# A change to a kernel

A Trainium2 kernel in raw Bass. Each change is traced through the code before it is run; then its result is given, and at the end why.

## The inputs

From the reference program:

~~~python
kernel_name = 'mk_xattn_ffn_d1_seqx_r4_e6dd6f'
~~~

The reference program's inputs, by name, type and shape:

~~~text
x: float32 [32, 128, 512]
ctx_2048: float32 [32, 128, 512]
mask_Bx1xSxS_fk0: float32 [32, 1, 128, 128]
L0_xattn_Wq: float32 [512, 512]
L0_xattn_Wk: float32 [512, 512]
L0_xattn_Wv: float32 [512, 512]
L0_xattn_Wo: float32 [512, 512]
L0_xattn_gate: float32 [1, 32, 1, 1]
L0_ffn_router_w: float32 [8, 512]
L0_ffn_w1: float32 [8, 704, 512]
L0_ffn_w2: float32 [8, 512, 352]
~~~

## The kernel

This version passes the check below. Parts that the changes do not touch are left out, as marked.

~~~python
from contextlib import ExitStack
import numpy as np
import concourse.bass as bass
from concourse import mybir
F32, F32R, F16 = mybir.dt.float32, mybir.dt.float32r, mybir.dt.float16
BF16, I32, U32 = mybir.dt.bfloat16, mybir.dt.int32, mybir.dt.uint32
ALU, ACT, AX = mybir.AluOpType, mybir.ActivationFunctionType, mybir.AxisListType
P = 128
NB = 32
T = NB * P
D = 512
NC_ = D // P
NH = 32
HD = D // NH
NE = 8
F = 352
FCH = [(0, 128), (128, 128), (256, 96)]
WS = 64.0
# ... lines 19 to 24 stand in the diff
SLOTS = 2 * T // P + NE - 1
TAB = 16
TERMS = ((0, 0), (0, 1), (1, 0))
class Batch:
    def __init__(self, it, off, unroll=2):
        self.it, self.off, self.unroll = it, off, unroll
        self.n = unroll * it + off
        self.par = off % 2
    def shift(self, d):
        return Batch(self.it, self.off + d, self.unroll)
    def use(self, buffers):
        return self.unroll // buffers * self.it + self.off // buffers
class Event:
    def __init__(self, sem, per=1):
        self.sem, self.per = sem, per
    def at(self, batch, k=None):
        value = self.per * batch.n + (self.per if k is None else k)
        return max(value, 0) if isinstance(value, int) else value
# ... lines 43 to 47 left out
    def at(self, batch):
        value = 16 * batch.use(len(self.sems)) + 16
        return max(value, 0) if isinstance(value, int) else value
def attention_phase(nc, ctx, dram, keep):
    def sb(name, shape, dt):
        return ctx.enter_context(nc.sbuf_tensor(name, shape, dt))
    def ps(name, shape, dt):
        return ctx.enter_context(nc.psum_tensor(name, shape, dt))
    def ev(name, per=1):
        return Event(keep["semaphores"].enter_context(nc.semaphore(name)), per)
    def ld(name, n):
        return Loaded([keep["semaphores"].enter_context(nc.semaphore(f"{name}{k}")) for k in range(n)])
    w1s, count, ident16, held = keep["w1s"], keep["count"], keep["ident16"], keep["held"]
    entry, tab = keep["entry"], keep["tab"]
    wst = keep["wst"]
    iot, slot, tiles, ends, ex, begin, valid, at, exi, ati = keep["slots"]
    wts = keep["qkv"] + [sb("w_o", [P, NC_, 2, D], F16)]
    wq, wk, wv, wo = wts
    identr = sb("identr", [P, P], F32R)
    identf = sb("identf", [P, P], F32)
# ... lines 68 to 74 stand in the diff
    xres = sb("xres", [P, 2, D], F32)
    cin = sb("cin", [P, D], F32)
    msk = sb("msk", [P, 2, P], F32)
    mskp = sb("mskp", [P, 2, 2, P], F32R)
    stat = sb("stat", [P, 2, 8], F32)
    mv = sb("mv", [P, 2, 4], F32)
    mhalf = sb("mhalf", [P, 1], F32)
    scale = sb("scale", [P, 1], F32)
    xcs = sb("xcs", [P, 2, D], F16)
    xT = sb("xT", [P, 2, NC_, P], F16)
    cT = sb("cT", [P, 2, NC_, P], F16)
    t1 = sb("t1", [P, D], F32)
    t2 = sb("t2", [P, D], F32)
    qs = sb("qs", [P, NH, 4, HD], F16)
    ks = sb("ks", [P, NH, 4, HD], F16)
    aks = sb("aks", [P, NH, 4, HD], F16)
    qz = sb("qz", [P, PAIRS, 2, P], F16)
    kk = sb("kk", [P, 2, PAIRS, P], F16)
    kst, akst = kk[:, 0], kk[:, 1]
# ... lines 94 to 100 stand in the diff
    rc = sb("rc", [P, NH, 2], F32)
    nat = sb("nat", [P, D], F32)
    oT = sb("oT", [P, 2, NC_, P], F16)
    x2 = sb("x2", [P, D], F32)
    ohs = sb("ohs", [P, 2, D], F16)
    hT = sb("hT", [P, 2, NC_, P], F16)
    rwf = sb("rwf", [P, NC_, NE], F32)
    rw = sb("rw", [P, NC_, 2, NE], F16)
    lg = sb("lg", [P, NE], F32)
    top = sb("top", [P, 8], F32)
    key = sb("key", [P, 2, NE], F32)
    lowest = sb("lowest", [P, 2], F32)
    gap = sb("gap", [P, 4], F32)
    w2nd = sb("w2nd", [P, 1], F32)
    iota8 = sb("iota8", [P, NE], F32)
    ebase = sb("ebase", [P, NE], F32)
    oh = sb("oh", [P, 2, NE], F32)
    sel = sb("sel", [P, NE], BF16)
# ... lines 119 to 126 left out
    ma = [ps(f"ma{k}", [P, 512], F32) for k in range(2)]
    md = [ps(f"md{k}", [P, 512], F32) for k in range(2)]
    sm = [bank[:, :].rearrange("p (a n) -> p a n", a=4) for bank in md]
    def half(bank):
        return bank[:, :].bitcast(F16).rearrange("p (a n) -> p a n", a=8)
    x_in, c_in, m_in, w_in = ld("x_in", 2), ld("c_in", 1), ld("m_in", 2), ld("w_in", 1)
    out_st, h2_st = ld("out_st", 1), ld("h2_st", 1)
    list_st, list_held = ev("list_st", 16 * NE), ev("list_held")
    const_in, wt_in = ld("const_in", 1), [ld(f"wt_in{k}", 1) for k in range(4)]
    pool_c, dve_c, act_c = ev("pool_c"), ev("dve_c"), ev("act_c")
    iot_d = ev("iot_d")
    wt_hi, wt_lo = ev("wt_hi"), ev("wt_lo")
    x_part = ev("x_part", 2)
    x_ve, x_rs, x_kept, x_n = (ev(n) for n in ("x_ve", "x_rs", "x_kept", "x_n"))
    x_hi, x_lo, x_tp, x_T = ev("x_hi"), ev("x_lo"), ev("x_tp"), ev("x_T")
    c_hi, c_lo, c_tp, c_T = ev("c_hi"), ev("c_lo"), ev("c_tp"), ev("c_T")
    ak_p, av_p, q_p, k_p, v_p = (ev(n) for n in ("ak_p", "av_p", "q_p", "k_p", "v_p"))
    ak_hi, ak_lo, av_v, v_v = ev("ak_hi"), ev("ak_lo"), ev("av_v"), ev("v_v")
    q_t1, q_t2, q_r, q_hi, q_lo = (ev(n) for n in ("q_t1", "q_t2", "q_r", "q_hi", "q_lo"))
    k_t1, k_t2, k_r, k_hi, k_lo = (ev(n) for n in ("k_t1", "k_t2", "k_r", "k_hi", "k_lo"))
    m_hi, m_lo = ev("m_hi"), ev("m_lo")
# ... lines 148 to 154 stand in the diff
    h_part = ev("h_part", 2)
    h_ve, h_rs, h_n, h_hi, h_lo = (ev(n) for n in ("h_ve", "h_rs", "h_n", "h_hi", "h_lo"))
    h_tp, h_T, r_p, r_lg = (ev(n) for n in ("h_tp", "h_T", "r_p", "r_lg"))
    r_pick = ev("r_pick", 10)
    r_gap, r_ex, r_weigh = ev("r_gap"), ev("r_ex"), ev("r_weigh", 4)
    r_sel, r_un, r_row = (ev(n) for n in ("r_sel", "r_un", "r_row"))
    f_p, f_c, f_pos, f_cnt, f_step = ev("f_p"), ev("f_c"), ev("f_pos"), ev("f_cnt"), ev("f_step", 4)
    block = ctx.enter_context(nc.Block())
    A0 = Batch(0, 0)
    def walk(eng, step, first, last):
        def near(b, lacks):
            step(b, *(None if d in lacks else b.shift(d) for d in (-2, -1, 1, 2)))
        first(Batch(0, 0))
        near(Batch(0, 0), (-2, -1))
        near(Batch(0, 1), (-2,))
        near(Batch(0, 2), ())
        near(Batch(0, 3), ())
        with eng.Fori(0, NB // 2 - 3) as it:
            near(Batch(it, 4), ())
            near(Batch(it, 5), ())
        near(Batch(0, NB - 2), (2,))
        near(Batch(0, NB - 1), (1, 2))
        last(Batch(0, NB - 1))
    def heads(t):
        return t[:, :].rearrange("p (h d) -> p h d", d=HD)
    def twice(t):
# ... lines 181 to 189 stand in the diff
            source = dram["x"](n)
            sp.wait_ge(x_kept.sem, x_kept.at(n.shift(-2)))
            sp.wait_ge(x_n.sem, x_n.at(n.shift(-2)))
            sp.dma_start(xin[:, n.par, :], source).then_inc(x_in.sem(n), 16)
        def load_c(n):
            source = dram["ctx"](n)
            sp.wait_ge(c_lo.sem, c_lo.at(n.shift(-1)))
            sp.dma_start(cin[:, :], source).then_inc(c_in.sem(n), 16)
        def load_m(n):
            source = dram["mask"](n)
            sp.wait_ge(m_lo.sem, m_lo.at(n.shift(-2)))
            sp.wait_ge(s_own.sem, s_own.at(n.shift(-2)))
            sp.dma_start(msk[:, n.par, :], source).then_inc(m_in.sem(n), 16)
        def load_w(n):
            source = dram["w1"](n)
            sp.wait_ge(w_lo.sem, w_lo.at(n.shift(-1)))
            sp.dma_start(wst[:, :], source).then_inc(w_in.sem(n), 16)
        def store(n):
# ... lines 208 to 213 left out
        for k, n in enumerate((0, 1, 2, 3)):
            stage = keep["stage"](n)
            sp.dma_start(stage, dram["w"][n]).then_inc(wt_in[n].sems[0], 16)
            if k == 0:
# ... lines 218 to 221 left out
                sp.dma_start(tg[:, :], dram["gate"].to_broadcast([P, NH])).then_inc(const_in.sems[0], 16)
# ... lines 223 to 242 left out
        walk(sp, step, lambda b: None, last)
        sp.wait_ge(out_st.sem(Batch(0, NB - 1)), out_st.at(Batch(0, NB - 1)))
        sp.wait_ge(h2_st.sem(Batch(0, NB - 1)), h2_st.at(Batch(0, NB - 1)))
    @block.gpsimd
    def _(pool):
        marks = [0]
        def const(ins):
            ins.then_inc(pool_c.sem, 1)
            marks[0] += 1
            pool.wait_ge(pool_c.sem, marks[0])
        const(pool.memset(mhalf[:, :], -0.5))
        const(pool.memset(held[:, 2:4], 1.0))
        const(pool.memset(scale[:, :], WS))
        const(pool.memset(identf[:, :], 1.0))
        const(pool.affine_select(out=identf[:, :], in_=identf[:, :], compare_op=ALU.is_equal, fill=0.0,
                                 base=0, pattern=[[-1, P]], channel_multiplier=1))
        const(pool.memset(vv[:, :, :, :, HD:VW], 1.0))
        const(pool.memset(qz[:, :, :, :], 0.0))
# ... lines 261 to 270 stand in the diff
        const(pool.tensor_copy(tok[:, 0:1], posi[:, 0:1]))
        const(pool.tensor_scalar(tok[:, 1:2], tok[:, 0:1], -1.0, float(T - 1), ALU.mult, ALU.add))
        const(pool.tensor_scalar(ebase[:, :], iota8[:, :], float(T), None, ALU.mult))
        const(pool.memset(count[:, :], 0.0))
        def stage_a(n):
            pool.wait_ge(x_ve.sem, x_ve.at(n))
            pool.tensor_tensor(mv[:, 0, 3:4], mv[:, 0, 2:3], mhalf[:, :], ALU.pow).then_inc(x_rs.sem, 1)
        def x_low(n):
            pool.wait_ge(x_hi.sem, x_hi.at(n))
            pool.tensor_tensor(xcs[:, 1, :], nat[:, :], xcs[:, 0, :], ALU.subtract).then_inc(x_lo.sem, 1)
        def keep_x(n):
            pool.wait_ge(x_in.sem(n), x_in.at(n))
            pool.wait_ge(x_2.sem, x_2.at(n.shift(-2)))
            one = held[:, 2:3].to_broadcast([P, D])
            pool.tensor_tensor(xres[:, n.par, :], xin[:, n.par, :], one, ALU.mult).then_inc(x_kept.sem, 1)
        def rotate(n, e1, e2, er, eh, el, high, rest):
            pool.wait_ge(e1.sem, e1.at(n))
            pool.wait_ge(e2.sem, e2.at(n))
# ... lines 289 to 291 left out
            pool.tensor_tensor(rest, twice(t1), high, ALU.subtract).then_inc(el.sem, 1)
# ... lines 293 to 308 left out
        def w_slice(n):
            pool.wait_ge(w_in.sem(n), w_in.at(n))
            by = scale[:, :].to_broadcast([P, 2 * F])
            pool.tensor_tensor(wst[:, :], wst[:, :], by, ALU.mult).then_inc(w_sc.sem, 1)
            pool.wait_ge(w_hi.sem, w_hi.at(n))
            pool.wait_ge(w_sc.sem, w_sc.at(n))
            pool.tensor_tensor(slice_of(n, 1), wst[:, :], slice_of(n, 0),
                               ALU.subtract).then_inc(w_lo.sem, 1)
        def own_out(n):
            pool.wait_ge(n_rc.sem, n_rc.at(n))
            pool.tensor_tensor(avs[:, :, 0, 0:HD], avs[:, :, 0, 0:HD],
                               rc[:, :, 0:1].to_broadcast([P, NH, HD]), ALU.mult).then_inc(n_o1.sem, 1)
# ... lines 321 to 339 left out
        def last(n):
            pool.wait_ge(w_lo.sem, w_lo.at(n))
            pool.iota(iot, pattern=[[1, SLOTS]], base=0, channel_multiplier=0).then_inc(iot_d.sem, 1)
# ... lines 343 to 349 left out
    def _(act):
# ... lines 351 to 367 left out
        def x_turned(n):
            act.wait_ge(x_tp.sem, x_tp.at(n))
            act.wait_ge(v_p.sem, v_p.at(n.shift(-1)))
            act.activation(xT[:, :, :, :].rearrange("p a c n -> p (a c) n"), half(ma[0]),
                           ACT.Copy).then_inc(x_T.sem, 1)
        def ctx_turned(n):
            act.wait_ge(c_tp.sem, c_tp.at(n))
            act.wait_ge(av_p.sem, av_p.at(n.shift(-1)))
            act.activation(cT[:, :, :, :].rearrange("p a c n -> p (a c) n"), half(ma[0]),
                           ACT.Copy).then_inc(c_T.sem, 1)
        def ak_high(n):
            act.wait_ge(ak_p.sem, ak_p.at(n))
            act.wait_ge(stk_t.sem, stk_t.at(n.shift(-1)))
            act.activation(aks[:, :, 0:4:2, :], twice(ma[1]), ACT.Copy, scale=1 / WS).then_inc(ak_hi.sem, 1)
        def adapter_values(n):
            act.wait_ge(av_p.sem, av_p.at(n))
            act.wait_ge(av_pe.sem, av_pe.at(n.shift(-2)))
            act.activation(vv[:, n.par, 1, :, 0:HD], heads(ma[1]), ACT.Copy, scale=1 / WS).then_inc(av_v.sem, 1)
        def mask_hi(n):
            act.wait_ge(m_in.sem(n), m_in.at(n))
            act.wait_ge(t_pe.sem, t_pe.at(n.shift(-2)))
# ... lines 389 to 397 left out
        def own_values(n):
            act.wait_ge(v_p.sem, v_p.at(n))
            act.wait_ge(av_pe.sem, av_pe.at(n.shift(-2)))
            act.activation(vv[:, n.par, 0, :, 0:HD], heads(ma[0]), ACT.Copy, scale=1 / WS).then_inc(v_v.sem, 1)
        def stack_out(n, g):
            act.wait_ge(t_pe.sem, t_pe.at(n.shift(-1), 2 * g + 2))
            act.wait_ge(stk_t.sem, stk_t.at(n, g + 1))
            bank, pairs = half(ma[g % 2]), slice(2 * g, 2 * g + 2)
            for j in range(2):
                r = slice(64 * j, 64 * j + 64)
                act.activation(qz[r, pairs, j, :], bank[r, 0:2], ACT.Copy)
            keys = bank[:, 2:6].rearrange("p (k a) n -> p k a n", k=2)
            act.activation(kk[:, :, pairs, :], keys, ACT.Copy).then_inc(stk_o.sem, 1)
        def exps(n, u):
            path = u % 2
            act.wait_ge(t_pe.sem, t_pe.at(n, u + 1))
            act.wait_ge(av_pe.sem, av_pe.at(n, u - 1))
            act.activation(pr[:, path, :, :], st[path][:, :, :], ACT.Exp).then_inc(p_ex.sem, 1)
# ... lines 416 to 423 left out
        def out_T(n):
            act.wait_ge(o_tp.sem, o_tp.at(n))
            act.wait_ge(o_p.sem, o_p.at(n.shift(-1)))
            act.activation(oT[:, :, :, :].rearrange("p a c n -> p (a c) n"), half(md[0]),
# ... lines 428 to 432 left out
        def h_transposed(n):
            act.wait_ge(h_tp.sem, h_tp.at(n))
            act.wait_ge(r_p.sem, r_p.at(n.shift(-1)))
            act.activation(hT[:, :, :, :].rearrange("p a c n -> p (a c) n"), half(md[0]), ACT.Copy).then_inc(h_T.sem, 1)
# ... lines 437 to 439 left out
        def step(b, c, d, n, m):
            for u in range(2 * GROUPS):
# ... lines 442 to 474 left out
        def first(n):
# ... lines 476 to 483 left out
            for g in range(GROUPS):
# ... lines 485 to 497 left out
    def _(dve):
        def ctx_lo(n):
            dve.wait_ge(c_hi.sem, c_hi.at(n))
            dve.tensor_tensor(xcs[:, 1, :], cin[:, :], xcs[:, 0, :], ALU.subtract).then_inc(c_lo.sem, 1)
        def mask_lo(n):
            dve.wait_ge(m_hi.sem, m_hi.at(n))
            dve.tensor_tensor(mskp[:, n.par, 1, :], msk[:, n.par, :], mskp[:, n.par, 0, :].bitcast(F32),
                              ALU.subtract).then_inc(m_lo.sem, 1)
        def x_low(n):
            dve.wait_ge(x_hi.sem, x_hi.at(n))
            dve.tensor_tensor(xcs[:, 1, :], nat[:, :], xcs[:, 0, :], ALU.subtract).then_inc(x_lo.sem, 1)
        def stats_x(n):
            dve.wait_ge(x_in.sem(n), x_in.at(n))
            dve.bn_stats(stat[:, 0, 0:6], xin[:, n.par, :]).then_inc(x_part.sem, 1)
            dve.wait_ge(x_part.sem, x_part.at(n, 1))
            dve.memset(held[:, 0:1], 0.0)
            dve.bn_aggr(mv[:, 0, 0:2], stat[:, 0, 0:6]).then_inc(x_part.sem, 1)
            dve.wait_ge(x_part.sem, x_part.at(n, 2))
            dve.tensor_scalar(mv[:, 0, 2:3], mv[:, 0, 1:2], EPS, None, ALU.add).then_inc(x_ve.sem, 1)
        def norm_x(n):
            dve.wait_ge(x_rs.sem, x_rs.at(n))
            dve.wait_ge(h_hi.sem, h_hi.at(n.shift(-3)))
# ... lines 520 to 526 stand in the diff
        dve.tensor_copy(ident_bf[:, :], identf[:, :]).then_inc(dve_c.sem, 1)
        for k, n in enumerate((0, 1, 2, 3)):
            if k == 0:
                stats_x(A0)
                norm_x(A0)
            if k == 1:
                x_low(A0)
                mask_lo(A0)
            dve.wait_ge(wt_hi.sem, k + 1)
            dve.scalar_tensor_tensor(out=wts[n][:, :, 1, :], in0=keep["stage"](n), scalar=WS,
                                     in1=wts[n][:, :, 0, :], op0=ALU.mult, op1=ALU.subtract).then_inc(wt_lo.sem, 1)
        dve.wait_ge(act_c.sem, 2)
        dve.scalar_tensor_tensor(out=rw[:, :, 1, :], in0=rwf[:, :, :], scalar=WS, in1=rw[:, :, 0, :],
                                 op0=ALU.mult, op1=ALU.subtract).then_inc(dve_c.sem, 1)
        dve.wait_ge(const_in.sem(A0), const_in.at(A0.shift(2)))
        def ak_low(n):
            dve.wait_ge(ak_hi.sem, ak_hi.at(n))
            for j in range(2):
                i = dve.scalar_tensor_tensor(out=aks[:, :, 2 * j + 1, :], in0=heads(ma[1]), scalar=1 / WS,
                                             in1=aks[:, :, 0, :], op0=ALU.mult, op1=ALU.subtract)
            i.then_inc(ak_lo.sem, 1)
        def rotate(n, tab, bank, proj, e1, e2, free):
            dve.wait_ge(proj.sem, proj.at(n))
            free()
            cos = rope[:, tab, :].unsqueeze(1).to_broadcast([P, NH, HD])
            dve.tensor_tensor(heads(t1), heads(bank), cos, ALU.mult).then_inc(e1.sem, 1)
            for j in range(2):
                a, z = slice(8 * j, 8 * j + 8), slice(8 - 8 * j, 16 - 8 * j)
                sin = rope[:, tab + 1, a].unsqueeze(1).to_broadcast([P, NH, HD // 2])
                i = dve.tensor_tensor(heads(t2)[:, :, a], heads(bank)[:, :, z], sin, ALU.mult)
            i.then_inc(e2.sem, 1)
        def rotate_q(n):
            def free():
                dve.wait_ge(k_lo.sem, k_lo.at(n.shift(-1)))
                dve.wait_ge(k_hi.sem, k_hi.at(n.shift(-1)))
            rotate(n, 0, ma[0], q_p, q_t1, q_t2, free)
        def rotate_k(n):
            def free():
                dve.wait_ge(q_lo.sem, q_lo.at(n))
                dve.wait_ge(q_hi.sem, q_hi.at(n))
            rotate(n, 2, ma[1], k_p, k_t1, k_t2, free)
        def maxima(n, g):
            dve.wait_ge(s_pe.sem, s_pe.at(n, g + 1))
            dve.wait_ge(s_own.sem, s_own.at(n, g))
            dve.tensor_reduce(mx[:, 1, 4 * g:4 * g + 4], sm[1][:, :, :], AX.X, ALU.max).then_inc(s_ad.sem, 1)
            for j in range(4):
                h = 4 * g + j
# ... lines 574 to 596 stand in the diff
                dve.wait_ge(n_o.sem, n_o.at(n.shift(-1)))
            dve.tensor_copy(avs[:, 8 * o:8 * o + 8, :, :], av[o % 2][:, :, :, :]).then_inc(av_s.sem, 1)
        def norm_out(n):
            dve.wait_ge(av_s.sem, av_s.at(n))
            dve.reciprocal(rc[:, :, :], avs[:, :, :, HD]).then_inc(n_rc.sem, 1)
            dve.wait_ge(n_rc.sem, n_rc.at(n))
            dve.tensor_tensor(rc[:, :, 1], rc[:, :, 1], tg[:, :], ALU.mult).then_inc(n_rg.sem, 1)
            dve.wait_ge(n_rg.sem, n_rg.at(n))
            dve.tensor_tensor(avs[:, :, 1, 0:HD], avs[:, :, 1, 0:HD],
                              rc[:, :, 1:2].to_broadcast([P, NH, HD]), ALU.mult).then_inc(n_o2.sem, 1)
        def sum_out(n, x_batch):
            if x_batch:
                dve.wait_ge(x_hi.sem, x_hi.at(x_batch))
                dve.wait_ge(x_lo.sem, x_lo.at(x_batch))
            dve.wait_ge(n_o1.sem, n_o1.at(n))
            dve.wait_ge(n_o2.sem, n_o2.at(n))
            dve.wait_ge(h_hi.sem, h_hi.at(n.shift(-1)))
            dve.wait_ge(h_lo.sem, h_lo.at(n.shift(-1)))
            dve.tensor_tensor(heads(nat), avs[:, :, 0, 0:HD], avs[:, :, 1, 0:HD], ALU.add).then_inc(n_o.sem, 1)
        def out_low(n):
            dve.wait_ge(o_hi.sem, o_hi.at(n))
            dve.tensor_tensor(ohs[:, 1, :], nat[:, :], ohs[:, 0, :], ALU.subtract).then_inc(o_lo.sem, 1)
        def residual(n):
# ... lines 620 to 622 left out
            dve.scalar_tensor_tensor(out=x2[:, :], in0=md[1][:, :], scalar=1 / WS, in1=xres[:, n.par, :],
                                     op0=ALU.mult, op1=ALU.add).then_inc(x_2.sem, 1)
# ... lines 625 to 631 left out
        def norm_h(n):
# ... lines 633 to 635 left out
            dve.tensor_scalar(nat[:, :], x2[:, :], mv[:, 1, 0:1], mv[:, 1, 3:4], ALU.subtract,
                              ALU.mult).then_inc(h_n.sem, 1)
        def h_low(n):
            dve.wait_ge(h_hi.sem, h_hi.at(n))
            dve.tensor_tensor(ohs[:, 1, :], nat[:, :], ohs[:, 0, :], ALU.subtract).then_inc(h_lo.sem, 1)
        def router_logits(n):
            dve.wait_ge(r_p.sem, r_p.at(n))
            dve.tensor_copy(lg[:, :], md[1][:, 0:NE]).then_inc(r_lg.sem, 1)
        def router_top(n):
# ... lines 645 to 648 left out
            dve.tensor_tensor(gap[:, 0:1], top[:, 1:2], top[:, 0:1], ALU.subtract).then_inc(r_gap.sem, 1)
            for k in range(2):
                dve.tensor_scalar(key[:, k, :], lg[:, :], top[:, k:k + 1], -float(NE), ALU.is_equal,
                                  ALU.mult).then_inc(r_pick.sem, 1)
# ... lines 653 to 655 left out
                if k:
                    dve.scalar_tensor_tensor(out=key[:, k, :], in0=oh[:, 0, :], scalar=2.0 * NE,
                                             in1=key[:, k, :], op0=ALU.mult, op1=ALU.add).then_inc(r_pick.sem, 1)
# ... lines 659 to 666 left out
        def router_counts(n):
            dve.wait_ge(f_p.sem, f_p.at(n))
            dve.tensor_tensor(pos[:, :], md[1][:, 0:NE], count[:, :], ALU.add).then_inc(f_c.sem, 1)
            dve.wait_ge(f_c.sem, f_c.at(n))
            dve.tensor_tensor(count[:, :], md[1][:, NE:2 * NE], count[:, :], ALU.add).then_inc(f_cnt.sem, 1)
        def router_weights(n):
# ... lines 673 to 677 left out
            dve.tensor_tensor(w2nd[:, :], gap[:, 1:2], gap[:, 3:4], ALU.mult).then_inc(r_weigh.sem, 1)
            dve.tensor_scalar(wsel[:, :], oh[:, 0, :], gap[:, 3:4], None, ALU.mult).then_inc(r_weigh.sem, 1)
# ... lines 680 to 682 left out
            dve.tensor_copy(row[:, :, :].bitcast(I32)[:, :, 0], tok[:, 0:1].to_broadcast([P, NE]))
            dve.scalar_tensor_tensor(out=row[:, :, 1], in0=oh[:, 1, :], scalar=w2nd[:, :], in1=wsel[:, :],
                                     op0=ALU.mult, op1=ALU.add).then_inc(r_row.sem, 1)
            dve.tensor_scalar(unsel[:, :], sel[:, :], -1.0, 1.0, ALU.mult, ALU.add).then_inc(r_un.sem, 1)
            dve.wait_ge(r_un.sem, r_un.at(n))
            dve.scalar_tensor_tensor(out=pos[:, :], in0=unsel[:, :], scalar=tok[:, 1:2], in1=pos[:, :],
                                     op0=ALU.mult, op1=ALU.add).then_inc(f_step.sem, 1)
# ... lines 690 to 693 left out
            dve.tensor_tensor(key[:, :, :], oh[:, :, :], pos[:, :].unsqueeze(1).to_broadcast([P, 2, NE]),
                              ALU.mult).then_inc(f_step.sem, 1)
# ... lines 696 to 701 left out
        def step(b, c, d, n, m):
# ... lines 703 to 719 left out
            values_out(b, 0)
            if d:
                residual(d)
                norm_h(d)
                h_low(d)
            if n:
                ak_low(n)
            values_out(b, 1)
            if d:
                router_logits(d)
            if m:
                stats_x(m)
            if n:
                maxima(n, 0)
            if m:
                norm_x(m)
            if n:
                maxima(n, 1)
# ... lines 738 to 749 stand in the diff
            rotate_k(n)
            ak_low(n)
            stats_x(n.shift(1))
# ... lines 753 to 759 stand in the diff
            router_top(n.shift(-1))
            out_low(n)
            router_counts(n.shift(-1))
            router_weights(n.shift(-1))
            residual(n)
            norm_h(n)
            h_low(n)
            router_logits(n)
            router_top(n)
            router_counts(n)
            router_weights(n)
            experts_slots()
        def experts_slots():
            past = qs[:, :, :, :].rearrange("p h a n -> p (h a n)").bitcast(F32)[:, 0:SLOTS * NE]
            past2 = ks[:, :, :, :].rearrange("p h a n -> p (h a n)").bitcast(F32)[:, 0:SLOTS * NE]
            past, past2 = (t.rearrange("p (s e) -> p s e", e=NE) for t in (past, past2))
            steps = t1[:, 0:NE * (T // P)].rearrange("p (e k) -> p e k", e=NE)
            made = [0]
# ... lines 778 to 783 left out
            table(dve.tensor_scalar(steps[:, 0, :], slot[:, 0:T // P], float(P), None, ALU.mult))
            table(dve.tensor_copy(steps[:, 1:NE, :], steps[:, 0:1, :].to_broadcast([P, NE - 1, T // P])))
            table(dve.tensor_tensor(steps[:, :, :], count[:, :].unsqueeze(2).to_broadcast([P, NE, T // P]),
# ... lines 787 to 789 left out
            table(dve.tensor_tensor(past[:, :, :], ends[:, :].unsqueeze(1).to_broadcast([P, SLOTS, NE]),
                                    slot[:, :].unsqueeze(2).to_broadcast([P, SLOTS, NE]), ALU.is_le))
            table(dve.tensor_tensor(past2[:, :, :], past[:, :, :],
                                    tiles[:, :].unsqueeze(1).to_broadcast([P, SLOTS, NE]), ALU.mult))
# ... lines 794 to 796 left out
            table(dve.tensor_tensor(ex[:, :], ex[:, :], valid[:, :], ALU.mult))
            table(dve.tensor_tensor(at[:, :], slot[:, :], begin[:, :], ALU.subtract))
            table(dve.scalar_tensor_tensor(out=at[:, :], in0=ex[:, :], scalar=float(T // P), in1=at[:, :],
                                           op0=ALU.mult, op1=ALU.add))
            table(dve.tensor_copy(exi[:, :], ex[:, :]))
            table(dve.tensor_tensor(ati[:, :], at[:, :], valid[:, :], ALU.mult))
# ... lines 803 to 805 left out
    def _(pe):
        def transposes(bank, src):
            for part in range(2):
                for c in range(NC_):
                    i = pe.transpose(half(bank)[:, part * NC_ + c, :], src[:, part, c * P:(c + 1) * P], ident16[:, :])
            return i
        def project(bank, xt, w, cols=D):
            for n in range(len(TERMS) * NC_):
                (a, z), c = TERMS[n // NC_], n % NC_
                i = pe.matmul(bank[:, 0:cols], xt[:, a, c, :], w[:, c, z, :], start=(n == 0), stop=(n == 11))
# ... lines 816 to 818 left out
        def x_turn(n):
            pe.wait_ge(x_hi.sem, x_hi.at(n))
            pe.wait_ge(x_lo.sem, x_lo.at(n))
            pe.wait_ge(v_v.sem, v_v.at(n.shift(-1)))
            transposes(ma[0], xcs).then_inc(x_tp.sem, 1)
        def q(n):
            pe.wait_ge(x_T.sem, x_T.at(n))
            project(ma[0], xT, wq).then_inc(q_p.sem, 1)
        def k(n):
            pe.wait_ge(av_v.sem, av_v.at(n.shift(-1)))
            project(ma[1], xT, wk).then_inc(k_p.sem, 1)
        def ctx_turn(n):
            pe.wait_ge(c_hi.sem, c_hi.at(n))
            pe.wait_ge(c_lo.sem, c_lo.at(n))
            pe.wait_ge(q_t1.sem, q_t1.at(n))
            pe.wait_ge(q_t2.sem, q_t2.at(n))
            transposes(ma[0], xcs).then_inc(c_tp.sem, 1)
        def ak(n):
            pe.wait_ge(c_T.sem, c_T.at(n))
            pe.wait_ge(k_t1.sem, k_t1.at(n))
            pe.wait_ge(k_t2.sem, k_t2.at(n))
# ... lines 840 to 845 stand in the diff
            project(ma[1], cT, wv).then_inc(av_p.sem, 1)
        def turn_pairs(src, bank, at, p0, count):
            for p in range(count):
                pair = src[:, 2 * (p0 + p):2 * (p0 + p) + 2, :, :].rearrange("q h a d -> q (h a d)")
                i = pe.transpose(half(bank)[:, at + p, :], pair, ident16[:, :])
            return i
        def stack(n, g):
            if g == 0:
                pe.wait_ge(q_lo.sem, q_lo.at(n))
                pe.wait_ge(k_lo.sem, k_lo.at(n))
                pe.wait_ge(ak_lo.sem, ak_lo.at(n))
            if g >= 2:
                pe.wait_ge(stk_o.sem, stk_o.at(n, g - 1))
            turn_pairs(qs, ma[g % 2], 0, 2 * g, 2)
            turn_pairs(ks, ma[g % 2], 2, 2 * g, 2)
            turn_pairs(aks, ma[g % 2], 4, 2 * g, 2).then_inc(stk_t.sem, 1)
        def scores(n, g):
            pe.wait_ge(stk_o.sem, stk_o.at(n, g + 1))
            if g == 0:
                pe.wait_ge(r_lg.sem, r_lg.at(n.shift(-2)))
            for path, keys, used in ((1, akst, s_ad), (0, kst, s_own)):
                pe.wait_ge(used.sem, used.at(n, g))
                for j in range(4):
                    h = 4 * g + j
# ... lines 870 to 885 stand in the diff
                pe.wait_ge(p_ex.sem, p_ex.at(n, u - 1))
            bank, keys = st[path], (kst, akst)[path]
            for j in range(2):
                p = 2 * g + j
                pe.matmul(bank[:, 2 * j:2 * j + 2, :], keys[:, p, :], qz[:, p, :, :], start=(j == 0), stop=False,
                          skip_group_check=True)
            if path == 0:
                for part in range(2):
                    pe.matmul(bank[:, :, :], mskp[:, n.par, part, :],
                              identr[:, :].unsqueeze(1).to_broadcast([P, 4, P]), start=False, stop=False,
# ... lines 896 to 902 stand in the diff
            g, path = u // 2, u % 2
            pe.wait_ge(p_ex.sem, p_ex.at(n, u + 1))
            if u == 0:
                pe.wait_ge(av_v.sem, av_v.at(n))
                pe.wait_ge(v_v.sem, v_v.at(n))
            if u % 4 == 0:
                pe.wait_ge(av_s.sem, av_s.at(n, u // 4 - 1))
            for j in range(4):
                h = 4 * g + j
                i = pe.matmul(av[g // 2 % 2][:, h % 8, path, :], pr[:, path, j, :], vv[:, n.par, path, h, :],
                              start=True, stop=True)
            i.then_inc(av_pe.sem, 1)
        def out_turn(n):
            pe.wait_ge(o_hi.sem, o_hi.at(n))
            pe.wait_ge(o_lo.sem, o_lo.at(n))
            transposes(md[0], ohs).then_inc(o_tp.sem, 1)
        def out_project(n):
            pe.wait_ge(o_T.sem, o_T.at(n))
            pe.wait_ge(f_cnt.sem, f_cnt.at(n.shift(-1)))
            pe.wait_ge(f_c.sem, f_c.at(n.shift(-1)))
            project(md[1], oT, wo).then_inc(o_p.sem, 1)
        def h_turn(n):
            pe.wait_ge(h_lo.sem, h_lo.at(n))
            pe.wait_ge(h_hi.sem, h_hi.at(n))
            transposes(md[0], ohs).then_inc(h_tp.sem, 1)
        def router(n):
            pe.wait_ge(h_T.sem, h_T.at(n))
            project(md[1], hT, rw, NE).then_inc(r_p.sem, 1)
        def places(n):
            pe.wait_ge(r_sel.sem, r_sel.at(n))
            pe.matmul(md[1][:, 0:NE], tri[:, :], sel[:, :], start=True, stop=True)
            pe.matmul(md[1][:, NE:2 * NE], ones[:, :], sel[:, :], start=True, stop=True).then_inc(f_p.sem, 1)
        def step(b, c, d, n, m):
            for u in range(2 * GROUPS):
# ... lines 937 to 940 left out
                    k(n)
                    ctx_turn(n)
                if u == 2 and d:
                    out_turn(d)
                if u == 3 and c:
                    places(c)
                if u == 4 and d:
                    out_project(d)
                if u == 5 and n:
                    ak(n)
                if u == 7 and d:
                    h_turn(d)
                if u == 8 and d:
                    router(d)
                if u >= 8 and n:
                    stack(n, u - 8)
                if u >= 9 and n:
# ... lines 958 to 963 stand in the diff
                v(n)
                avp(n)
# ... lines 966 to 972 stand in the diff
            wait_weight(1)
            q(n)
            wait_weight(2)
            k(n)
            ctx_turn(n)
            ak(n)
            stack(n, 0)
            for g in range(GROUPS):
# ... lines 981 to 992 stand in the diff
            out_project(n)
            h_turn(n)
            router(n)
            places(n)
        walk(pe, step, first, last)
def expert_phase(nc, ctx, dram, keep):
    def sb(name, shape, dt):
        return ctx.enter_context(nc.sbuf_tensor(name, shape, dt))
    def ps(name, shape, dt):
        return ctx.enter_context(nc.psum_tensor(name, shape, dt))
    def sem(name):
        return keep["semaphores"].enter_context(nc.semaphore(name))
    def ev(name, per=1):
        return Event(sem(name), per)
    w1s, count, ident16, held = keep["w1s"], keep["count"], keep["ident16"], keep["held"]
    entry, tab = keep["entry"], keep["tab"]
    iot, slot, tiles, ends, ex, begin, valid, at, exi, ati = keep["slots"]
# ... lines 1010 to 1022 left out
    shift = sb("shift", [P, NE - 1], F32)
# ... lines 1024 to 1031 left out
    py = ps("py", [P, 8, P], F16)
    y2 = [ps(f"y2_{k}", [P, 512], F32) for k in range(2)]
    w2_in = keep["w2_in"]
    w2_hi, w2_lo = ev("w2_hi"), ev("w2_lo")
# ... lines 1036 to 1038 left out
    gather_held = ev("gather_held")
    kept_in = ev("kept_in", 16)
    x2_in, o_st = (Loaded([sem(f"{n}{k}") for k in range(LB)]) for n in ("x2_in", "o_st"))
    res_in = [Event(sem(f"res_in{k}"), 32) for k in range(LB)]
    i_cp, res_held, sum_1, sum_2 = ev("i_cp"), ev("res_held"), ev("sum_1"), ev("sum_2")
    w_row, g_tp, g_T, gate_p, up_p, g_silu, y_a, y_hi, y_lo, y_tp, y_T, y_p, y_o = (
        ev(n) for n in ("w_row", "g_tp", "g_T", "gate_p", "up_p", "g_silu", "y_a", "y_hi", "y_lo", "y_tp",
# ... lines 1046 to 1073 left out
    def _(sp):
# ... lines 1075 to 1088 left out
        def step(s, is_first, is_last):
# ... lines 1090 to 1096 left out
            for k in range(2):
                if isinstance(s.n, int) and s.n == LB + k:
                    some = slice(k * (NB // LB // 2), (k + 1) * (NB // LB // 2))
# ... lines 1100 to 1178 left out
    def _(dve):
# ... lines 1180 to 1184 left out
        for e in range(NE):
            dve.wait_ge(w2_hi.sem, w2_hi.at(Batch(0, 0), 2 * e + 2))
            dve.scalar_tensor_tensor(out=w2s[:, e, 0:2, 1, :], in0=w2f[e % LB][:, 0:2, :], scalar=WS,
                                     in1=w2s[:, e, 0:2, 0, :], op0=ALU.mult, op1=ALU.subtract).then_inc(w2_lo.sem, 1)
            dve.scalar_tensor_tensor(out=w2s[0:96, e, 2, 1, :], in0=w2f[e % LB][0:96, 2, :], scalar=WS,
                                     in1=w2s[0:96, e, 2, 0, :], op0=ALU.mult, op1=ALU.subtract).then_inc(w2_lo.sem, 1)
        def result_rows():
            table(dve.tensor_scalar(last_of[:, :], slot[:, 1:NE], float(T), None, ALU.mult))
            table(dve.tensor_scalar(shift[:, :], tiles[:, 0:NE - 1], float(P), -float(T), ALU.mult, ALU.add))
            entries = entry[:, :, :].rearrange("p b k -> p (b k)")
            table(dve.tensor_tensor(beyond[:, :, :], entries.unsqueeze(2).to_broadcast([P, 2 * NB, NE - 1]),
                                    last_of[:, :].unsqueeze(1).to_broadcast([P, 2 * NB, NE - 1]), ALU.is_ge))
            table(dve.tensor_tensor(beyond[:, :, :], beyond[:, :, :],
                                    shift[:, :].unsqueeze(1).to_broadcast([P, 2 * NB, NE - 1]), ALU.mult))
# ... lines 1199 to 1201 left out
        def step(s, is_first, is_last):
            dve.wait_ge(l_in.sem(s), l_in.at(s))
            dve.wait_ge(y_o.sem, y_o.at(s.shift(-2)))
            dve.scalar_tensor_tensor(out=wrow[:, s.par:s.par + 1], in0=lrow[:, s.off % LB, 1:2],
                                     scalar=1 / (WS * YS), in1=valid[:, bass.ds(s.n, 1)],
                                     op0=ALU.mult, op1=ALU.mult).then_inc(w_row.sem, 1)
# ... lines 1208 to 1211 left out
            dve.scalar_tensor_tensor(out=ya[:, :], in0=y1[s.par][1][:, 0:F], scalar=YS / WS, in1=sg[:, :],
                                     op0=ALU.mult, op1=ALU.mult).then_inc(y_a.sem, 1)
            dve.wait_ge(y_hi.sem, y_hi.at(s))
            dve.tensor_tensor(yp[:, 1, :], ya[:, :], yp[:, 0, :], ALU.subtract).then_inc(y_lo.sem, 1)
            dve.wait_ge(y_tp.sem, y_tp.at(s))
            dve.wait_ge(y_p.sem, y_p.at(s.shift(-1)))
            for part in range(2):
                dve.tensor_copy(yT[:, part, 0:2, :], py[:, KF * part:KF * part + 2, :])
                i = dve.tensor_copy(yT[0:96, part, 2, :], py[0:96, KF * part + 2, :])
# ... lines 1221 to 1245 left out
    def _(pe):
        def turn_rows(s):
            pe.wait_ge(g_in.sem(s), g_in.at(s))
            pe.wait_ge(g_T.sem, g_T.at(s.shift(-1)))
            for part in range(2):
                for c in range(NC_):
                    i = pe.transpose(px[:, part * NC_ + c, :], hg[:, s.par, part, c * P:(c + 1) * P], ident16[:, :])
# ... lines 1253 to 1263 left out
        def turn_inner(s):
            pe.wait_ge(y_hi.sem, y_hi.at(s))
            pe.wait_ge(y_lo.sem, y_lo.at(s))
            for part in range(2):
                for k, (f0, fn) in enumerate(FCH):
                    i = pe.transpose(py[0:fn, KF * part + k, :], yp[:, part, f0:f0 + fn], ident16[:, :])
# ... lines 1270 to 1348 left out
def kernel(x, ctx_2048, mask_Bx1xSxS_fk0, L0_xattn_Wq, L0_xattn_Wk, L0_xattn_Wv, L0_xattn_Wo, L0_xattn_gate,
# ... lines 1350 to 1356 left out
    arrays = {
        "x": np.asarray(x), "ctx": np.asarray(ctx_2048), "mask": np.asarray(mask_Bx1xSxS_fk0).reshape(NB, P, P),
        "wq": chunks(L0_xattn_Wq), "wk": chunks(L0_xattn_Wk), "wv": chunks(L0_xattn_Wv), "wo": chunks(L0_xattn_Wo),
        "gate": np.asarray(L0_xattn_gate).reshape(1, NH), "router": chunks(np.asarray(L0_ffn_router_w).T),
# ... lines 1361 to 1371 left out
~~~

## The check

Each version is built for the chip and then run in the instruction-level simulator with its race detector on. The run must end, and the outputs must be finite and agree with the reference within bounds. A version can fail by a data race, a semaphore race, a deadlock, NaN or inf, wrong values, a read of memory that it has not written, or a refusal by the build. The simulator fills memory that was never written with NaN and refuses most reads of bytes that still belong to an earlier tile.

## Change 1, to the kernel above

~~~diff
--- before.py
+++ after.py
@@ -19,6 +19,7 @@
 YS = 16.0
 EPS = 1e-5
 PAIRS = NH // 2
+HH = NH // 2
 GROUPS = NH // 4
 VW = HD + 1
 LB = 4
@@ -68,7 +69,7 @@
     ident_bf = sb("ident_bf", [P, P], BF16)
     tri = sb("tri", [P, P], BF16)
     ones = sb("ones", [P, P], BF16)
-    hsel = sb("hsel", [3 * NH, NH], BF16)
+    hsel = sb("hsel", [3 * NH, 2, HH], BF16)
     rope = sb("rope", [P, 4, HD], F32)
     tg = sb("tg", [P, NH], F32)
     xin = sb("xin", [P, 2, D], F32)
@@ -94,7 +95,7 @@
     vv = sb("vv", [P, 2, 2, NH, VW], F32)
     mx = sb("mx", [P, 2, NH], F32)
     mr = sb("mr", [P, 2, NH], F32)
-    mp = sb("mp", [P, 2, 3, NH], BF16)
+    mp = sb("mp", [P, 2, 2, 3, HH], BF16)
     mT = sb("mT", [3 * NH, 2, P], BF16)
     pr = sb("pr", [P, 2, 4, P], F32)
     avs = sb("avs", [P, NH, 2, VW], F32)
@@ -148,7 +149,7 @@
     w_sc, w_hi, w_lo = ev("w_sc"), ev("w_hi"), ev("w_lo")
     stk_t, stk_o = ev("stk_t", GROUPS), ev("stk_o", GROUPS)
     s_pe, s_ad, s_own = ev("s_pe", GROUPS), ev("s_ad", GROUPS), ev("s_own", GROUPS)
-    m_part, mp3, mp_t, m_T = ev("m_part", 4), ev("mp3"), ev("mp_t"), ev("m_T")
+    m_part, mp3, mp_t, m_T = ev("m_part", 8), ev("mp3", 2), ev("mp_t", 2), ev("m_T", 2)
     t_pe, p_ex, av_pe, av_s = ev("t_pe", 2 * GROUPS), ev("p_ex", 2 * GROUPS), ev("av_pe", 2 * GROUPS), ev("av_s", 4)
     n_rc, n_rg, n_o1, n_o2, n_o = (ev(n) for n in ("n_rc", "n_rg", "n_o1", "n_o2", "n_o"))
     o_hi, o_lo, o_tp, o_T, o_p, x_2 = (ev(n) for n in ("o_hi", "o_lo", "o_tp", "o_T", "o_p", "x_2"))
@@ -181,9 +182,8 @@
         return heads(t).unsqueeze(2).to_broadcast([P, NH, 2, HD])
     def slice_of(n, part):
         return w1s[:, bass.ds(n.n, 1), part, :].rearrange("p a n -> p (a n)")
-    def m_bank():
-        return md[0][:, :].bitcast(BF16)[:, 0:2 * P].rearrange(
-            "p (a n) -> p a n", a=2)
+    def m_bank(k):
+        return (ma, md)[k][0][:, :].bitcast(BF16)[:, 6 * P:7 * P]
     @block.sync
     def _(sp):
         def load_x(n):
@@ -261,10 +261,12 @@
         const(pool.memset(ones[:, :], 1.0))
         const(pool.affine_select(out=tri[:, :], in_=ones[:, :], compare_op=ALU.is_gt, fill=0.0,
                                  base=0, pattern=[[1, P]], channel_multiplier=-1))
-        const(pool.memset(hsel[:, :], 0.0))
-        for part in range(3):
-            const(pool.affine_select(out=hsel[:, :], in_=hsel[:, :], compare_op=ALU.not_equal, fill=1.0,
-                                     base=-NH * part, pattern=[[-1, NH]], channel_multiplier=1))
+        const(pool.memset(hsel[:, :, :], 0.0))
+        for path in range(2):
+            for part in range(3):
+                const(pool.affine_select(out=hsel[:, path, :], in_=hsel[:, path, :], compare_op=ALU.not_equal,
+                                         fill=1.0, base=-HH * (3 * path + part), pattern=[[-1, HH]],
+                                         channel_multiplier=1))
         const(pool.iota(posi[:, 0:NE], pattern=[[1, NE]], base=0, channel_multiplier=0))
         const(pool.tensor_copy(iota8[:, :], posi[:, 0:NE]))
         const(pool.iota(posi[:, 0:1], pattern=[[1, 1]], base=0, channel_multiplier=1))
@@ -520,7 +522,7 @@
             dve.wait_ge(h_lo.sem, h_lo.at(n.shift(-3)))
             dve.tensor_scalar(nat[:, :], xin[:, n.par, :], mv[:, 0, 0:1], mv[:, 0, 3:4], ALU.subtract,
                               ALU.mult).then_inc(x_n.sem, 1)
-        pool_c_all = 20
+        pool_c_all = 23
         dve.wait_ge(pool_c.sem, pool_c_all)
         dve.tensor_copy(ident16[:, :], identf[:, :]).then_inc(dve_c.sem, 1)
         dve.tensor_copy(identr[:, :], identf[:, :]).then_inc(dve_c.sem, 1)
@@ -574,23 +576,27 @@
                 i = dve.tensor_tensor_reduce(sm[0][:, j, :], sm[0][:, j, :], msk[:, n.par, :], 1.0, -3.4028235e38,
                                              ALU.add, ALU.max, mx[:, 0, h:h + 1])
             i.then_inc(s_own.sem, 1)
-        def neg_max(n):
-            dve.wait_ge(s_own.sem, s_own.at(n))
-            dve.wait_ge(s_ad.sem, s_ad.at(n))
-            dve.wait_ge(mp_t.sem, mp_t.at(n.shift(-1)))
-            p3 = [mp[:, :, k, :] for k in range(3)]
-            dve.tensor_scalar(p3[0], mx[:, :, :], -1.0, None, ALU.mult).then_inc(m_part.sem, 1)
-            dve.wait_ge(m_part.sem, m_part.at(n, 1))
-            dve.scalar_tensor_tensor(out=mr[:, :, :], in0=mx[:, :, :], scalar=-1.0, in1=p3[0],
+        def neg_max(n, k):
+            dve.wait_ge(s_own.sem, s_own.at(n, 4 * k + 4))
+            dve.wait_ge(s_ad.sem, s_ad.at(n, 4 * k + 4))
+            dve.wait_ge(mp_t.sem, mp_t.at(n.shift(-1), k + 1))
+            half_heads = slice(HH * k, HH * k + HH)
+            m, r = mx[:, :, half_heads], mr[:, :, half_heads]
+            p3 = [mp[:, k, :, part, :] for part in range(3)]
+            dve.tensor_scalar(p3[0], m, -1.0, None, ALU.mult).then_inc(m_part.sem, 1)
+            dve.wait_ge(m_part.sem, m_part.at(n, 4 * k + 1))
+            dve.scalar_tensor_tensor(out=r, in0=m, scalar=-1.0, in1=p3[0],
                                      op0=ALU.mult, op1=ALU.subtract).then_inc(m_part.sem, 1)
-            dve.wait_ge(m_part.sem, m_part.at(n, 2))
-            dve.tensor_copy(p3[1], mr[:, :, :]).then_inc(m_part.sem, 1)
-            dve.wait_ge(m_part.sem, m_part.at(n, 3))
-            dve.tensor_tensor(mr[:, :, :], mr[:, :, :], p3[1], ALU.subtract).then_inc(m_part.sem, 1)
-            dve.wait_ge(m_part.sem, m_part.at(n, 4))
-            dve.tensor_copy(p3[2], mr[:, :, :]).then_inc(mp3.sem, 1)
-            dve.wait_ge(mp_t.sem, mp_t.at(n))
-            dve.tensor_copy(mT[:, :, :], m_bank()[0:3 * NH]).then_inc(m_T.sem, 1)
+            dve.wait_ge(m_part.sem, m_part.at(n, 4 * k + 2))
+            dve.tensor_copy(p3[1], r).then_inc(m_part.sem, 1)
+            dve.wait_ge(m_part.sem, m_part.at(n, 4 * k + 3))
+            dve.tensor_tensor(r, r, p3[1], ALU.subtract).then_inc(m_part.sem, 1)
+            dve.wait_ge(m_part.sem, m_part.at(n, 4 * k + 4))
+            dve.tensor_copy(p3[2], r).then_inc(mp3.sem, 1)
+        def max_turned(n, k):
+            dve.wait_ge(mp_t.sem, mp_t.at(n, k + 1))
+            dve.wait_ge(t_pe.sem, t_pe.at(n.shift(-1), GROUPS * (k + 1)))
+            dve.tensor_copy(mT[:, k, :], m_bank(k)[0:3 * NH]).then_inc(m_T.sem, 1)
         def values_out(n, o):
             dve.wait_ge(av_pe.sem, av_pe.at(n, 4 * o + 4))
             if o == 0:
@@ -738,12 +744,17 @@
                 maxima(n, 2)
             values_out(b, 2)
             if n:
-                for g in range(3, 7):
-                    maxima(n, g)
+                maxima(n, 3)
+                neg_max(n, 0)
+                maxima(n, 4)
+                maxima(n, 5)
+                max_turned(n, 0)
+                maxima(n, 6)
             values_out(b, 3)
             if n:
                 maxima(n, 7)
-                neg_max(n)
+                neg_max(n, 1)
+                max_turned(n, 1)
         def first(n):
             rotate_q(n)
             ctx_lo(n)
@@ -753,7 +764,12 @@
             norm_x(n.shift(1))
             for g in range(GROUPS):
                 maxima(n, g)
-            neg_max(n)
+                if g == 3:
+                    neg_max(n, 0)
+                if g == 5:
+                    max_turned(n, 0)
+            neg_max(n, 1)
+            max_turned(n, 1)
         def last(n):
             norm_out(n)
             sum_out(n, None)
@@ -840,6 +856,7 @@
             project(ma[1], cT, wk).then_inc(ak_p.sem, 1)
         def v(n):
             pe.wait_ge(stk_o.sem, stk_o.at(n, GROUPS - 1))
+            pe.wait_ge(m_T.sem, m_T.at(n, 1))
             project(ma[0], xT, wv).then_inc(v_p.sem, 1)
         def avp(n):
             pe.wait_ge(stk_o.sem, stk_o.at(n))
@@ -870,16 +887,15 @@
                     i = pe.matmul(sm[path][:, j, :], qz[:, h // 2, h % 2, :], keys[:, h // 2, :],
                                   start=True, stop=True)
             i.then_inc(s_pe.sem, 1)
-        def max_turn(n):
-            pe.wait_ge(mp3.sem, mp3.at(n))
-            for path in range(2):
-                i = pe.transpose(m_bank()[0:3 * NH, path, :], mp[:, path, :, :].rearrange("p a h -> p (a h)"),
-                                 ident_bf[:, :])
-            i.then_inc(mp_t.sem, 1)
+        def max_turn(n, k):
+            pe.wait_ge(mp3.sem, mp3.at(n, k + 1))
+            pe.transpose(m_bank(k)[0:3 * NH], mp[:, k, :, :, :].rearrange("p a b h -> p (a b h)"),
+                         ident_bf[:, :]).then_inc(mp_t.sem, 1)
         def scores_T(n, u):
             g, path = u // 2, u % 2
+            if u % GROUPS == 0:
+                pe.wait_ge(m_T.sem, m_T.at(n, u // GROUPS + 1))
             if u == 0:
-                pe.wait_ge(m_T.sem, m_T.at(n))
                 pe.wait_ge(m_lo.sem, m_lo.at(n))
                 pe.wait_ge(m_hi.sem, m_hi.at(n))
             if u >= 2:
@@ -896,7 +912,8 @@
                               skip_group_check=True)
             for j in range(4):
                 h = 4 * g + j
-                i = pe.matmul(bank[:, j, :], hsel[:, h:h + 1].to_broadcast([3 * NH, P]), mT[:, path, :],
+                i = pe.matmul(bank[:, j, :], hsel[:, path, h % HH:h % HH + 1].to_broadcast([3 * NH, P]),
+                              mT[:, h // HH, :],
                               start=False, stop=(j == 3), skip_group_check=True)
             i.then_inc(t_pe.sem, 1)
         def values(n, u):
@@ -958,6 +975,8 @@
                     scores(n, u - 9)
                 if u:
                     values(b, u - 1)
+                if u == 14 and n:
+                    max_turn(n, 0)
             values(b, 2 * GROUPS - 1)
             if n:
                 scores(n, GROUPS - 1)
@@ -966,7 +985,7 @@
             if m:
                 x_turn(m)
             if n:
-                max_turn(n)
+                max_turn(n, 1)
         def first(n):
             pe.wait_ge(dve_c.sem, 1)
             x_turn(n)
@@ -981,12 +1000,14 @@
                 if g + 1 < GROUPS:
                     stack(n, g + 1)
                 scores(n, g)
+                if g == 5:
+                    max_turn(n, 0)
             wait_weight(4)
             pe.wait_ge(dve_c.sem, 4)
             v(n)
             avp(n)
             x_turn(n.shift(1))
-            max_turn(n)
+            max_turn(n, 1)
         def last(n):
             places(n.shift(-1))
             out_turn(n)
~~~

### Trace

**Step 1: hunks in order.**
- `HH = 16` is added.
- `hsel` becomes [96, 2, 16] BF16 and `mp` becomes [P, 2, 2, 3, 16]. Per-partition bytes are unchanged.
- `m_part` per 8; `mp3`, `mp_t`, `m_T` per 2.
- `m_bank(k)` is bf16 columns 768..895 of `ma[0]` (k=0) or `md[0]` (k=1). It was columns 0..255 of `md[0]`.
- The `hsel` build goes from 3 to 6 selects, and `pool_c_all` from 20 to 23.
- `neg_max(n, k)` is split from `max_turned(n, k)` on DVE, with new places in `step` and `first`.
- `v` waits on `m_T.at(n, 1)`.
- `max_turn(n, k)` is one transpose. `scores_T` waits on `m_T` at u=0 and u=8, and reads `hsel[:, path, h % HH]` and `mT[:, h // HH, :]`.
- `max_turn(n, 0)` runs at u=14 in `step` and at g=5 in `first`; `max_turn(n, 1)` sits at the end of both.

**Step 2: does the selector match the rows?** `mp[:, k]` flattens as (path, part, h), so row = 48·path + 16·part + h. The select fills 1 where p − h − 16(3·path + part) = 0: the same row. For h=21 and path=1: k=1, column 5, rows 53, 69, 85. Those hold the three parts of path 1, head 21. `mT` is [96, 2, 128] and the lhsT broadcast is [96, 128], so the contraction is 96 on both sides. Values agree.

**Step 3: does the pool count agree?** Six selects replace three, so 20 + 3 = 23. Every `const` waits on its own mark, so the loop's writes are sequential. Other waits on `pool_c` would be in unprinted lines.

**Step 4: semaphore arithmetic.** `neg_max` has four `m_part` increments per half, and its waits are 4k+1 to 4k+4. For n=0, k=1 they are 5, 6, 7, 8, and a batch ends at 8, equal to per. `mp3`, `mp_t` and `m_T` get one increment per half. For n=0 the shifted waits are `mp_t` 2·(−1)+1 = −1 and `t_pe` −16+8 = −8, both clamped to 0. `m_T.at(n, u // 8 + 1)` gives 1 and then 2. Each has one producing engine. Consistent.

**Step 5: can it deadlock?** In `step`, PE at u=14 issues `scores(n, 5)` before `max_turn(n, 0)`. DVE issues maxima 3, `neg_max(n, 0)`, maxima 4, 5, then `max_turned(n, 0)`, then maxima 6. Maxima 5 needs s_pe 6, which `scores(n, 5)` gives before the transpose. `max_turned` then gets its transpose; `scores(n, 6)` at u=15 needs maxima 5, done by then. `scores(n, 7)` needs maxima 6, which DVE reaches before `values_out(b, 3)`. `first` follows the same order. At the end, `max_turned(n, 1)` needs t_pe of the previous batch at 16, already issued. `v` needs m_T 1, which DVE produces before maxima 6. No cycle.

**Step 6: buffer reuse.** `mp[:, k]` is rewritten after the previous `mp_t` of that half. `mT[:, k]` is rewritten after `t_pe` 8(k+1) of the previous batch, and u=0..7 read `mT[:, 0]` only, since g≤3 means h≤15. `mr` halves are disjoint, and each in-place step has a wait. These close on `dve.wait_ge(t_pe.sem, t_pe.at(n.shift(-1), GROUPS * (k + 1)))` and the `mp_t` wait.

**Step 7: `md[0]` after the second turn.** `max_turn(n, 1)` waits for mp3 2, which follows all of `s_own`, so the DVE maxima have left `md[0]`. In the next step `out_turn(d)` at u=2 overwrites all eight slots of `md[0]`, slot 6 among them, while PE has waited only for m_T 1 at u=0. What protects DVE's read in `max_turned(n, 1)`? `out_turn` waits for `o_lo`, and `out_low(d)` follows that read on DVE. The Trainium skill describes VectorE's queue as strict FIFO, so the earlier read precedes that increment. This is weaker than the old full `m_T` wait, but ordered on that reading.

**Step 8: do bytes overlap in `ma[0]`?** `stack` for even g writes f16 slots 0..1, 2..3 and 4..5: bytes 0..1535. `m_bank(0)` is bf16 768..895: bytes 1536..1791. No byte is shared. `v` overwrites the whole bank, and its new `m_T` wait keeps DVE's read first.

**Step 9: is the bank itself exclusive?** Take `first`, where all the PE lines are printed. At g=5 PE runs `stack(n, 6)`, since g+1=6. That writes `ma[0]` and raises stk_t to 7. Then come `scores(n, 5)` and `max_turn(n, 0)`, which writes `ma[0]` again. Meanwhile ACT's `stack_out(n, 6)` is released by `act.wait_ge(stk_t.sem, stk_t.at(n, g + 1))`, value 7. It reads `ma[0]` with three activations, on partitions 0..63, 64..127 and all 128.

What makes the transpose wait for that read? `scores(n, 5)` waits for `stk_o.at(n, 6)`, that is stack_out 5, on `ma[1]`. It also waits for `s_ad` and `s_own` at 5, which are DVE maxima 4 and come from scores 4. `max_turn` waits for mp3 1, which needs maxima 0..3. The first wait for stk_o 7 is in `scores(n, 6)`, after the transpose. No printed wait orders stack_out 6 against it.

PE therefore writes partitions 0..95 of bank `ma[0]` while ACT may be reading the same bank and quadrants. The Trainium skill says that such a pair raises `PSUM_COLLISION` even on disjoint columns, and asks for guarding by bank × quadrant, not address.

**Step 10: the same place in `step`, and DVE.** At u=14 `stack(n, 6)` precedes `values(b, 13)`, which waits for p_ex 14. Whether ACT issues stack_out 6 before that exponential is in unprinted lines. DVE's `max_turned(n, 0)` waits for mp_t 1 and t_pe only, so its read of `ma[0]` has no stk_o 7 behind it either. ACT and DVE reads of one bank also collide by that rule. The old `max_turn` used `md[0]` only after every maximum had been taken, so this sharing is new.

**Step 11: forecast.** Arithmetic, layout, counts and progress all hold. The one fault met is in the first batch: `max_turn(n, 0)` enters `ma[0]` with ACT's `stack_out(n, 6)` unordered. A detector working per bank should report a race. If only bytes are compared, or if the wait for maxima 4 happens to outlast ACT's read under a timed check, the version could pass. A data race is the expected first failure.

Verdict before the run: it fails with a data race (chance of passing: 31 in 100).

### Result

The version failed with a data race.

~~~text
PsumBankConflict: PSUM bank conflict (core 0): PE WRITE(ma0) and the earlier Activation READ(ma0) both use PSUM bank 4, partitions 0-31, and nothing orders them: the earlier instruction is Activation instruction #36 and engine PE is only synchronized with Activation instructions through #33.
Prior Instruction I-911 : ACT Activation out=[dt.float16@kk_set+1536:[[4096, 128], [2048, 2], [1, 256]]] in=[dt.float16@ma0_set+256:[[1024, 128], [1, 512]], 0, 1, 0] func=ActivationFunctionType.Copy  update:S[stk_o]++1
Current Instruction I-4251 :  PE Matmult wait:S[mp3]>=1 out=[dt.bfloat16@ma0_set+768:[[1024, 96], [1, 128]]] in=[dt.bfloat16@ident_bf_set:[[128, 128], [1, 128]], dt.bfloat16@mp_set:[[192, 128], [1, 96]]] start_tensor_calc=True stop_tensor_calc=True is_transpose=True tile_size=(128, 128) tile_position=(0, 0)  update:S[mp_t]++1
~~~

## Trying a fix

Step 9 found this fault: I-911, Activation #36, is the whole-partition read of `ma0` in `stack_out(n, 6)`, and I-4251 is `max_turn(n, 0)`, held only by `S[mp3]>=1`. PE is synchronized through #33. Step 10's placement at `u == 14` has the same gap.

~~~diff
--- before.py
+++ after.py
@@ -976,5 +976,5 @@
                 if u:
                     values(b, u - 1)
-                if u == 14 and n:
+                if u == 15 and n:
                     max_turn(n, 0)
             values(b, 2 * GROUPS - 1)
@@ -1001,5 +1001,5 @@
                     stack(n, g + 1)
                 scores(n, g)
-                if g == 5:
+                if g == 6:
                     max_turn(n, 0)
             wait_weight(4)
~~~

In both places the transpose now follows `scores(n, 6)`, which waits for stk_o 7, and `stack(n, 7)` uses `ma[1]`. DVE inherits that order through mp_t 1. `scores(n, 6)` needs only maxima 5, which precede `max_turned(n, 0)`, so the printed lines form no cycle, and no count changes. The risks left are an unprinted ACT order at `u == 15` and the order of `max_turned(n, 1)` on `md[0]` before the next `out_turn`. Chance of passing: 86 in 100.

The patched version passed the check.

The patched version passed the check; it was not run on a chip. The patch cures the fault by real order, `stk_o` 7 in `scores(n, 6)`. It gives up an overlap: `max_turned(n, 0)`, ahead of `maxima(n, 6)`, now waits for a turn behind `scores(n, 6)`. "has the same gap" for `u == 14` holds for PE's printed waits, but the order of ACT there is a guess at left-out lines, and neither hunk was tested alone.

## Why change 1 failed

No byte is shared: stacks use bytes 0 to 1535 of `ma[0]`, the transpose 1536 to 1791. The deciding rule, in the Trainium skill's PSUM page and the message, goes by bank and quadrant. In the kernel before change 1 the transposes went to `md[0]`, after all maxima. By that page, a chip would raise `PSUM_COLLISION` and could damage data if the two overlap in time; not run.

The trace in hindsight. The forecast was right, and for the real cause. Step 9 decided it and holds. Step 8 had rightly cleared the bytes, and Step 9 then asked about the bank.

Step 3 (other `pool_c` waits), Step 7 (where `out_low(d)` stands in `step`) and Step 10 (ACT's order in `step`) rest on left-out lines. The message settles the pair in `first` only.

The second doubt of Step 10, DVE's read of `ma[0]` beside stack_out 6, is absent from the patched version: DVE waits for `mp_t`, and PE has waited for `stk_o` 7 in `scores(n, 6)` before that increment.

To carry over. When a transpose or matmul is moved into spare columns of a PSUM bank that another engine still evacuates, check that PE is ordered, by a wait of its own or through another engine, after that engine's earlier reads of the same bank and quadrants, since disjoint bytes do not separate the two.
